# A change to a kernel

A Trainium2 kernel in raw Bass. Each change is traced through the code before it is run; then its result is given, and at the end why.

## The inputs

From the reference program:

~~~python
kernel_name = 'mk_adj_resnorm_d2_adj_r2_7dd7e8'
~~~

The reference program's inputs, by name, type and shape:

~~~text
x: float32 [64, 128, 128]
adj: float32 [64, 128, 128]
nodemask: float32 [64, 128]
L0_gnn_W1: float32 [5, 128, 256]
L0_gnn_b1: float32 [5, 256]
L0_gnn_W2: float32 [5, 256, 128]
L0_gnn_b2: float32 [5, 128]
L0_gnn_fusion_w: float32 [5]
L1_gnn_weight: float32 [5, 128, 128]
L1_gnn_w_ih: float32 [384, 128]
L1_gnn_w_hh: float32 [384, 128]
L1_gnn_b_ih: float32 [384]
L1_gnn_b_hh: float32 [384]
~~~

## The kernel

This version passes the check below.

~~~python
import concourse.bass as bass
from concourse import mybir
from contextlib import ExitStack
B, N, D = 64, 128, 128
GROUPS = [list(range(25)), [0, 1, 2, 3, 4, 5, 6, 7, 8], [0, 9, 10, 11, 12, 13, 14],
          [6, 7, 8, 12, 13, 14], [3, 4, 5, 9, 10, 11]]
NG = len(GROUPS)
FN = 25
HID = 256
HC = HID // 128
LAYERS = 5
GATES = 3 * D
EPS = 1e-5
CB = 16
CHUNKS = B // CB
SB = 4
SLOTS = CB // SB
COLS = SB * N
STEPS = LAYERS * SLOTS
TILES = [(0, 4, b) for b in range(0, CB, 4)] + [(1, 8, 0), (1, 8, 8)] + [(g, 16, 0) for g in (2, 3, 4)]
NT = len(TILES)
ROWS = [len(GROUPS[g]) * k for g, k, _ in TILES]
TA = [t for t in range(NT) if TILES[t][0] == 0]
TB = [t for t in range(NT) if TILES[t][0] != 0]
OFF = {}
for half in (TA, TB):
    at = 0
    for t in half:
        OFF[t] = at
        at += ROWS[t]
COLS_A, COLS_B = sum(ROWS[t] for t in TA), sum(ROWS[t] for t in TB)
def runs(nodes):
    out = []
    for i, v in enumerate(nodes):
        if out and v == out[-1][1] + out[-1][2]:
            out[-1][2] += 1
        else:
            out.append([i, v, 1])
    return [tuple(r) for r in out]
class Window:
    def __init__(self, sg, l, slot, turn, out, enter=False, stats1=None, apply1=None, stats2=None, apply2=None):
        self.sg, self.l, self.slot, self.turn, self.out, self.enter = sg, l, slot, turn, out, enter
        self.stats1, self.apply1, self.stats2, self.apply2 = stats1, apply1, stats2, apply2
        self.feed = out == "step" or enter
        self.k = sg * STEPS + l * SLOTS + slot
        self.prev = (slot - 1) % SLOTS
        self.old = (slot - 2) % SLOTS
        self.visit = sg * SLOTS + slot - 2
        self.turned = sg * (STEPS - SLOTS) + l * SLOTS + slot - 2
        self.batch = (self.visit + SLOTS) * SB if enter else sg * CB + self.old * SB
def opening(sg, first=False):
    return Window(sg, 0, 0, None if first else "leave", None if first else "leave", enter=not first)
def supergroup(eng, sg, first=False, more=True):
    left, coming = (sg - 1) * SLOTS, (sg + 1) * SLOTS
    for slot in range(1, SLOTS):
        yield Window(sg, 0, slot, "step", "step" if slot >= 2 else None if first else "leave",
                     enter=slot == 1 and not first,
                     stats2=(left, 0) if slot == 2 and not first else None,
                     apply2=(left, 0) if slot == 3 and not first else None)
    with eng.Fori(1, LAYERS - 1) as l:
        for slot in range(SLOTS):
            yield Window(sg, l, slot, "step", "step",
                         stats1=coming + l - 1 if slot == 0 and more else None,
                         apply1=coming + l - 1 if slot == 1 and more else None,
                         stats2=(left + l, l) if slot == 2 and not first else None,
                         apply2=(left + l, l) if slot == 3 and not first else None)
    for slot in range(SLOTS):
        yield Window(sg, LAYERS - 1, slot, "leave" if slot else "step", "leave" if slot >= 2 else "step",
                     enter=more and slot >= 2,
                     stats1=coming + 3 if slot == 0 and more else None,
                     apply1=coming + 3 if slot == 1 and more else None,
                     stats2=None if more or slot < 3 else (sg * SLOTS, 0))
def windows(eng):
    yield opening(0, first=True)
    yield from supergroup(eng, 0, first=True)
    yield opening(1)
    with eng.Fori(1, CHUNKS - 1) as sg:
        yield from supergroup(eng, sg)
        yield opening(sg + 1)
    yield from supergroup(eng, CHUNKS - 1, more=False)
    yield None
def build(nc, x, adj, nodemask, W1, b1, W2, b2, fusion_w, weight, w_ih, w_hh, b_ih, b_hh, out):
    f32, f32r = mybir.dt.float32, mybir.dt.float32r
    ALU, ACT, AX = mybir.AluOpType, mybir.ActivationFunctionType, mybir.AxisListType
    ctx = ExitStack()
    with ctx:
        ctx.enter_context(nc.allow_non_contiguous_dma(reason="small rows of the adjacency"))
        def sb(name, shape, dt=f32):
            return ctx.enter_context(nc.sbuf_tensor(name, shape, dt))
        def sem(name):
            return ctx.enter_context(nc.semaphore(name))
        xn = sb("xn", [128, B, D])
        an = sb("an", [128, B, N])
        ident = sb("ident", [128, 128])
        w1 = sb("w1", [128, NG, HID])
        w2 = sb("w2", [128, NG, HC, D])
        rows = sb("rows", [NG * HC + NG + 6, 128])
        biasc = sb("biasc", [128, NG * HC + NG + 6])
        maskr = sb("maskr", [B, N])
        maskc = sb("maskc", [128, B])
        wh = sb("wh", [128, 2, GATES], f32r)
        wf = sb("wf", [128, LAYERS, 2, GATES], f32r)
        wcur = sb("wcur", [128, 2, GATES], f32r)
        gb = sb("gb", [128, 2])
        fw = sb("fw", [128, NG])
        fmx = sb("fmx", [128, 1])
        fsum = sb("fsum", [128, 1])
        fb2 = sb("fb2", [128, NG])
        ac = sb("ac", [128, CHUNKS, NT, FN])
        member = sb("member", [128, NT, FN])
        unit = sb("unit", [128, NT, FN])
        ksel = {k: sb(f"ksel{k}", [128, k]) for k in (4, 8, 16)}
        deg = sb("deg", [128, CHUNKS, NT])
        zero = sb("zero", [128, CHUNKS, NT])
        dinv = sb("dinv", [128, CHUNKS, NT])
        half = sb("half", [128, CHUNKS * NT])
        tile_data = sb("tile_data", [128, 2 * NT * D])
        xt = tile_data[:, 0:NT * D].rearrange("p (t d) -> p t d", t=NT)
        s2 = tile_data[:, NT * D:].rearrange("p (t d) -> p t d", t=NT)
        bda = sb("bda", [128, COLS_A])
        bdb = sb("bdb", [128, COLS_B])
        na = sb("na", [128, COLS_A])
        nb = sb("nb", [128, COLS_B])
        ya = sb("ya", [128, COLS_A])
        yb = sb("yb", [128, COLS_B])
        ha = sb("ha", [128, HC, COLS_A])
        hb = sb("hb", [128, HC, COLS_B])
        fused = sb("fused", [128, CB * FN + 128])
        part = sb("part", [128, COLS_B])
        hT = sb("hT", [128, SLOTS, COLS])
        hhi = sb("hhi", [128, SLOTS, COLS], f32r)
        hlo = sb("hlo", [128, SLOTS, COLS], f32r)
        nat = sb("nat", [128, SLOTS, SB, D])
        ghi = sb("ghi", [128, SLOTS, COLS], f32r)
        glo = sb("glo", [128, SLOTS, COLS], f32r)
        rg = sb("rg", [128, 2, COLS])
        zg = sb("zg", [128, 2, COLS])
        cg = sb("cg", [128, 2, COLS])
        ng = sb("ng", [128, 2, COLS])
        dg = sb("dg", [128, 2, COLS])
        wir = rg[:, 0, 0:GATES].rearrange("p (c d) -> p c d", c=3)
        whr = rg[:, 1, 0:GATES].rearrange("p (c d) -> p c d", c=3)
        wl = zg[:].rearrange("p o (l d) -> p (o l) d", d=D)[:, 0:LAYERS, :]
        wlt = cg[:].rearrange("p o (l d) -> p (o l) d", d=D)[:, 0:LAYERS, :]
        wit = ng[:, 0, 0:GATES]
        yo = tile_data[:, 0:SLOTS * SB * D].rearrange("p (b d) -> p b d", d=D)
        st1, ag1, rs1, nm1 = sb("st1", [128, SB, 6]), sb("ag1", [128, SB, 2]), sb("rs1", [128, SB]), sb("nm1", [128, SB])
        st2, ag2, rs2, nm2 = sb("st2", [128, SB, 6]), sb("ag2", [128, SB, 2]), sb("rs2", [128, SB]), sb("nm2", [128, SB])
        P = [ctx.enter_context(nc.psum_tensor(f"p{i}", [128, 512], f32)) for i in range(8)]
        PR, PH, PZ, PI, PT, PX = P[:6]
        PG = P[6:8]
        def b1c(g, c):
            return biasc[:, g * HC + c:g * HC + c + 1]
        BI = NG * HC + NG
        bin_, bhn = biasc[:, BI + 2:BI + 3], biasc[:, BI + 5:BI + 6]
        (w_in, wl_in, st_in, ac_in, xt_in, xa_in) = map(sem, ("w_in", "wl_in", "st_in", "ac_in", "xt_in", "xa_in"))
        ident_ok, ac_zero, dve_c, pool_c, exp_ok = map(sem, ("ident_ok", "ac_zero", "dve_c", "pool_c", "exp_ok"))
        prep_t, prep_a, prep_v, prep_f, prep_hi, prep_lo, fw_ok, b_ok = map(sem, (
            "prep_t", "prep_a", "prep_v", "prep_f", "prep_hi", "prep_lo", "fw_ok", "b_ok"))
        deg_ok, pow_ok, am_ok, bd_ok = map(sem, ("deg_ok", "pow_ok", "am_ok", "bd_ok"))
        t_ps, y_ps, h_ps, s_ps, o_ps, f_ps = map(sem, ("t_ps", "y_ps", "h_ps", "s_ps", "o_ps", "f_ps"))
        na_ok, nb_ok, ya_ok, yb_ok, ha_ok, hb_ok, sa_ok, sb_ok, oa_ok, ob_ok, fused_ok, x_ok, a_ok = map(sem, (
            "na_ok", "nb_ok", "ya_ok", "yb_ok", "ha_ok", "hb_ok", "sa_ok", "sb_ok", "oa_ok", "ob_ok", "fused_ok", "x_ok", "a_ok"))
        r_ps, i_ps, z_ps, T_ps, X_ps, F_ps, G_ps = map(sem, ("r_ps", "i_ps", "z_ps", "T_ps", "X_ps", "F_ps", "G_ps"))
        r_ok, z_ok, n_ok, t1_ok, c_ok, d_ok, e_ok, h_ok = map(sem, ("r_ok", "z_ok", "n_ok", "t1_ok", "c_ok", "d_ok", "e_ok", "h_ok"))
        hi_ok, lo_ok, nat_ok, ghi_ok, glo_ok, wcur_ok, hTx_ok = map(sem, (
            "hi_ok", "lo_ok", "nat_ok", "ghi_ok", "glo_ok", "wcur_ok", "hTx_ok"))
        bn1, ln1_st, ln1_rs, ln1_ok, x2_ok, sum_ok, bn2, ln2_st, ln2_rs, ln2_ok, out_ok = map(sem, (
            "bn1", "ln1_st", "ln1_rs", "ln1_ok", "x2_ok", "sum_ok", "bn2", "ln2_st", "ln2_rs", "ln2_ok", "out_ok"))
        yo_free, gathered, dev1, dev2 = map(sem, ("yo_free", "gathered", "dev1", "dev2"))
        waited = sem("waited")
        block = ctx.enter_context(nc.Block())
        def tile_rows(dram, c, t):
            g, k, b0 = TILES[t]
            for i, v, n in runs(GROUPS[g]):
                yield i * k, n * k, dram[bass.ds(c * CB + b0, k), v:v + n, :].rearrange("k n d -> n k d")
        def load_chunk(eng, c):
            for dst, src in ((xn, x), (an, adj)):
                for b in (0, CB // 2):
                    eng.dma_start(dst[:, bass.ds(c * CB + b, CB // 2), :],
                                  src[bass.ds(c * CB + b, CB // 2), :, :].rearrange("b n d -> n b d")).then_inc(xa_in, 16)
        def group_cols(g):
            mine = [t for t in TB if TILES[t][0] == g]
            return OFF[mine[0]], OFF[mine[-1]] + ROWS[mine[-1]]
        ADDS = sum(len(runs(GROUPS[TILES[t][0]])) for t in TB)
        N_RUNS = sum(len(runs(GROUPS[g])) for g, _, _ in TILES)
        @block.sync
        def _(sp):
            sp.wait_ge(ac_zero, 1)
            for c in range(CHUNKS):
                for t in range(NT):
                    for r0, n, src in tile_rows(adj, c, t):
                        sp.dma_start(ac[r0:r0 + n, c, t, :], src[:, :, 0:FN]).then_inc(ac_in, 16)
                if c == 0:
                    for t in range(NT):
                        for r0, n, src in tile_rows(x, 0, t):
                            sp.dma_start(xt[r0:r0 + n, t, :], src).then_inc(xt_in, 16)
            with sp.Fori(1, CHUNKS) as c:
                sp.wait_ge(xa_in, 64 * c)
                load_chunk(sp, c)
                sp.wait_ge(y_ps, 2 * c)
                for t in range(NT):
                    for r0, n, src in tile_rows(x, c, t):
                        sp.dma_start(xt[r0:r0 + n, t, :], src).then_inc(xt_in, 16)
            sp.sem_inc(yo_free, SLOTS)
            with sp.Fori(0, CHUNKS) as sg:
                for slot in range(SLOTS):
                    v = sg * SLOTS + slot
                    sp.wait_ge(ln2_ok, v + 1)
                    sp.dma_start(out[bass.ds(v * SB, SB), :, :].rearrange("b n d -> n b d"),
                                 yo[:, slot * SB:(slot + 1) * SB, :]).then_inc(out_ok, 16)
                    sp.wait_ge(out_ok, 16 * (v + 1))
                    sp.sem_inc(yo_free, 1)
            sp.wait_ge(out_ok, 16 * (B // SB))
        def wait_alone(eng, signal, value):
            eng.wait_ge(signal, value)
            eng.sem_inc(waited, 1)
        def counter(eng, signal):
            n = [0]
            def link(ins):
                n[0] += 1
                ins.then_inc(signal, 1)
                eng.wait_ge(signal, n[0])
            return link
        @block.gpsimd
        def _(pool):
            link = counter(pool, pool_c)
            link(nc.gpsimd.memset(ident[:], 0.0))
            nc.gpsimd.affine_select(out=ident[:], in_=ident[:], compare_op=ALU.not_equal, fill=1.0, base=0,
                                    pattern=[[-1, 128]], channel_multiplier=1).then_inc(ident_ok, 1)
            nc.gpsimd.memset(ac[:], 0.0).then_inc(ac_zero, 1)
            nc.gpsimd.memset(fused[:], 0.0)
            link(nc.gpsimd.memset(half[:], -0.5))
            pool.wait_ge(deg_ok, 1)
            nc.gpsimd.tensor_tensor(dinv[:].rearrange("p c t -> p (c t)"), deg[:].rearrange("p c t -> p (c t)"),
                                    half[:], ALU.pow).then_inc(pow_ok, 1)
            def spread(c):
                last = None
                for t0, nt, pieces in ((0, 4, [(0, 0, 1, 25)]), (4, 2, [(0, 0, 1, 9)]), (6, 1, [(0, 0, 1, 1), (1, 9, 1, 6)]),
                                       (7, 1, [(0, 6, 2, 3)]), (8, 1, [(0, 3, 2, 3)])):
                    k, r, o = TILES[t0][1], ROWS[t0], OFF[t0]
                    dst = bda if t0 == 0 else bdb
                    am = ac[0:r, bass.ds(c, 1), t0:t0 + nt, :].rearrange("p o t m -> p (o t) m")
                    for i, v, s, n in pieces:
                        src = am[:, :, v:v + n] if s == 1 else am[:, 0, v:v + 12].rearrange("p (s m) -> p s m", s=2)[:, :, 0:n]
                        a = nt * s
                        d = dst[0:r, o + i * k:o + i * k + a * n * k].rearrange("p (a m k) -> p a m k", a=a, k=k)
                        last = nc.gpsimd.tensor_tensor(
                            d, src.unsqueeze(3).to_broadcast([r, a, n, k]),
                            ksel[k][0:r, :].unsqueeze(1).unsqueeze(1).to_broadcast([r, a, n, k]), ALU.mult)
                last.then_inc(bd_ok, 1)
            def gather(c):
                pool.wait_ge(oa_ok, c + 1)
                pool.wait_ge(ob_ok, c + 1)
                f = fused[:, 0:CB * FN].rearrange("p (b n) -> p b n", n=FN)
                n_add = 0
                for t in TB:
                    g, k, b0 = TILES[t]
                    for i, v, n in runs(GROUPS[g]):
                        d = f[:, b0:b0 + k, v:v + n]
                        s = part[:, OFF[t] + i * k:OFF[t] + (i + n) * k].rearrange("p (n k) -> p k n", k=k)
                        if n_add:
                            pool.wait_ge(gathered, ADDS * c + n_add)
                        n_add += 1
                        last = nc.gpsimd.tensor_tensor(d, d, s, ALU.add).then_inc(gathered, 1)
                pool.wait_ge(gathered, ADDS * c + ADDS)
                pool.sem_inc(fused_ok, 1)
            pool.wait_ge(am_ok, 1)
            spread(0)
            with pool.Fori(0, CHUNKS - 1) as c:
                pool.wait_ge(t_ps, 2 * c + 2)
                spread(c + 1)
                gather(c)
            gather(CHUNKS - 1)
            def deviation(ag, rs, nm, done, visit):
                nc.gpsimd.tensor_scalar(rs, ag[:, :, 1], EPS, 1.0, ALU.add, ALU.mult).then_inc(done, 1)
                nc.gpsimd.tensor_scalar(nm, ag[:, :, 0], -1.0, 0.0, ALU.mult, ALU.add).then_inc(done, 1)
                pool.wait_ge(done, 3 * visit + 1)
                nc.gpsimd.tensor_tensor(rs, rs, half[:, 0:SB], ALU.pow).then_inc(done, 1)
                pool.wait_ge(done, 3 * visit + 3)
                return nc.gpsimd.tensor_tensor(nm, nm, rs, ALU.mult)
            def deviation1(visit):
                if not isinstance(visit, int) or visit:
                    pool.wait_ge(ln1_ok, visit)
                wait_alone(pool, ln1_st, visit + 1)
                deviation(ag1, rs1[:], nm1[:], dev1, visit).then_inc(ln1_rs, 1)
            def deviation2(visit):
                wait_alone(pool, ln2_st, visit + 1)
                deviation(ag2, rs2[:], nm2[:], dev2, visit).then_inc(ln2_rs, 1)
            for slot in range(SLOTS):
                deviation1(slot)
            for w in windows(pool):
                if w:
                    pool.wait_ge(n_ok, w.k + 1)
                    nc.gpsimd.tensor_tensor(dg[:, w.slot % 2, :], hT[:, w.slot, :], ng[:, w.slot % 2, :],
                                            ALU.subtract).then_inc(d_ok, 1)
                    if w.stats1 is not None:
                        deviation1(w.stats1)
                    if w.stats2:
                        deviation2(w.stats2[0])
                else:
                    for slot in range(1, SLOTS):
                        deviation2((CHUNKS - 1) * SLOTS + slot)
        @block.scalar
        def _(act):
            for i, (name, src) in enumerate((("b1", b1.rearrange("g (c h) -> (g c) h", c=HC)), ("b2", b2),
                                             ("b_ih", b_ih.rearrange("(c h) -> c h", h=128)),
                                             ("b_hh", b_hh.rearrange("(c h) -> c h", h=128)))):
                r0 = (0, NG * HC, NG * HC + NG, NG * HC + NG + 3)[i]
                act.dma_start(rows[r0:r0 + src.shape[0], :], src).then_inc(w_in, 16)
            act.dma_start(maskr[:], nodemask).then_inc(w_in, 16)
            act.dma_start(fw[:], fusion_w.partition_broadcast(128)).then_inc(w_in, 16)
            act.dma_start(wir, w_ih.rearrange("(c e) d -> e c d", c=3)).then_inc(wl_in, 16)
            act.dma_start(whr, w_hh.rearrange("(c e) d -> e c d", c=3)).then_inc(wl_in, 16)
            act.dma_start(wl, weight.rearrange("l c e -> c l e")).then_inc(wl_in, 16)
            act.dma_start(w1[:], W1.rearrange("g d h -> d g h")).then_inc(st_in, 16)
            act.dma_start(w2[:], W2.rearrange("g (c h) d -> h g c d", c=HC)).then_inc(st_in, 16)
            load_chunk(act, 0)
            act.wait_ge(fw_ok, 1)
            nc.scalar.activation(fw[:], fw[:], ACT.Exp, bias=fmx[:], accum_out=fsum[:]).then_inc(exp_ok, 1)
            act.wait_ge(prep_t, 1)
            nc.scalar.copy(wit, P[0][:, 0:GATES])
            act.wait_ge(prep_t, 2)
            nc.scalar.copy(wh[:, 0, :], P[1][:, 0:GATES]).then_inc(prep_hi, 1)
            act.wait_ge(prep_t, 3)
            nc.scalar.copy(wlt[:, 0:4, :], P[2][:].rearrange("p (l d) -> p l d", l=4))
            act.wait_ge(prep_t, 4)
            nc.scalar.copy(wlt[:, 4, :], P[3][:, 0:128])
            nc.scalar.copy(maskc[:], P[3][:, 256:256 + B])
            nc.scalar.copy(biasc[:], P[3][:, 128:128 + NG * HC + NG + 6]).then_inc(prep_a, 1)
            for l in range(LAYERS):
                act.wait_ge(prep_f, l + 1)
                nc.scalar.copy(wf[:, l, 0, :], P[(4 + l) % 8][:, 0:GATES]).then_inc(prep_hi, 1)
            act.wait_ge(b_ok, 1)
            with act.Fori(0, CHUNKS) as c:
                act.wait_ge(t_ps, 2 * c + 1)
                for t in TA:
                    r, o = ROWS[t], OFF[t]
                    dv = dinv[0:r, bass.ds(c, 1), t:t + 1].rearrange("p o t -> p (o t)")
                    last = nc.scalar.activation(na[0:r, o:o + r], P[0][0:r, o:o + r], ACT.Identity, scale=dv)
                last.then_inc(na_ok, 1)
                act.wait_ge(y_ps, 2 * c + 1)
                nc.scalar.copy(ya[:], P[2][:, 0:COLS_A]).then_inc(ya_ok, 1)
                for h in range(HC):
                    act.wait_ge(h_ps, 4 * c + 1 + h)
                    nc.scalar.activation(ha[:, h, :], P[4 + h][:, 0:COLS_A], ACT.Relu, bias=b1c(0, h)).then_inc(ha_ok, 1)
                act.wait_ge(s_ps, 3 * c + 1)
                nc.scalar.copy(s2[0:ROWS[0], 0:4, :], P[0][0:ROWS[0], :].rearrange("p (t d) -> p t d", t=4)).then_inc(sa_ok, 1)
                act.wait_ge(o_ps, 2 * c + 1)
                nc.scalar.activation(fused[:, 0:CB * FN].rearrange("p (t k n) -> p t n k", t=4, n=FN),
                                     P[3][:, 0:COLS_A].rearrange("p (t n k) -> p t n k", t=4, n=FN),
                                     ACT.Relu, bias=fb2[:, 0:1], scale=fw[:, 0:1]).then_inc(oa_ok, 1)
                act.wait_ge(o_ps, 2 * c + 2)
                for g in range(1, NG):
                    a, b = group_cols(g)
                    last = nc.scalar.activation(part[:, a:b], P[4][:, a:b], ACT.Relu, bias=fb2[:, g:g + 1], scale=fw[:, g:g + 1])
                last.then_inc(ob_ok, 1)
            def aggregated(m, s, par):
                act.wait_ge(G_ps, m + 1)
                nc.scalar.copy(ghi[:, s, :], PG[par][:]).then_inc(ghi_ok, 1)
            def norm1(visit):
                act.wait_ge(ln1_rs, visit + 1)
                for q in range(SB):
                    xq = xn[:, bass.ds(visit * SB + q, 1), :].rearrange("p o d -> p (o d)")
                    last = nc.scalar.activation(xq, xq, ACT.Identity, bias=nm1[:, q:q + 1], scale=rs1[:, q:q + 1])
                last.then_inc(ln1_ok, 1)
            def norm2(visit, slot):
                act.wait_ge(ln2_rs, visit + 1)
                for q in range(SB):
                    yq = yo[:, bass.ds(slot * SB + q, 1), :].rearrange("p o d -> p (o d)")
                    last = nc.scalar.activation(yq, yq, ACT.Identity, bias=nm2[:, q:q + 1], scale=rs2[:, q:q + 1])
                last.then_inc(ln2_ok, 1)
            for s in range(SLOTS):
                norm1(s)
            for s in range(SLOTS):
                act.wait_ge(X_ps, s + 1)
                nc.scalar.copy(hT[:, s, :], PX[:])
                nc.scalar.copy(hhi[:, s, :], PX[:]).then_inc(hi_ok, 1)
                aggregated(s, s, s % 2)
            for w in windows(act):
                if w:
                    k, s, p = w.k, w.slot, w.slot % 2
                    act.wait_ge(r_ps, k + 1)
                    nc.scalar.activation(rg[:, p, :], PR[:], ACT.Sigmoid, bias=gb[:, 0:1]).then_inc(r_ok, 1)
                    if w.out == "step":
                        act.wait_ge(T_ps, w.turned + 1)
                        nc.scalar.copy(nat[:, w.old], PT[:].rearrange("p (b d) -> p b d", b=SB)).then_inc(nat_ok, 1)
                    if w.enter:
                        act.wait_ge(X_ps, w.visit + SLOTS + 1)
                        nc.scalar.copy(hT[:, w.old, :], PX[:])
                        nc.scalar.copy(hhi[:, w.old, :], PX[:]).then_inc(hi_ok, 1)
                    if w.turn == "step":
                        act.wait_ge(h_ok, k)
                        nc.scalar.copy(hhi[:, w.prev, :], hT[:, w.prev, :]).then_inc(hi_ok, 1)
                    act.wait_ge(z_ps, k + 1)
                    nc.scalar.activation(zg[:, p, :], PZ[:], ACT.Sigmoid, bias=gb[:, 1:2]).then_inc(z_ok, 1)
                    act.wait_ge(c_ok, k + 1)
                    nc.scalar.activation(ng[:, p, :], cg[:, p, :], ACT.Tanh, bias=bin_).then_inc(n_ok, 1)
                    if w.feed:
                        aggregated(k + 2, w.old, s % 2)
                    if w.apply1 is not None:
                        norm1(w.apply1)
                    if w.apply2:
                        norm2(*w.apply2)
                else:
                    for slot in range(SLOTS):
                        norm2((CHUNKS - 1) * SLOTS + slot, slot)
        @block.vector
        def _(dve):
            link = counter(dve, dve_c)
            TT, TS, STT = nc.vector.tensor_tensor, nc.vector.tensor_scalar, nc.vector.scalar_tensor_tensor
            link(nc.vector.memset(member[:], 0.0))
            link(nc.vector.memset(unit[:], 0.0))
            dve.wait_ge(ident_ok, 1)
            for t, (g, k, _) in enumerate(TILES):
                for i, v, n in runs(GROUPS[g]):
                    nc.vector.memset(member[:, t, v:v + n], 1.0)
                    nc.vector.reduce_sum(unit[:, t, v:v + n],
                                         ident[:, i * k:(i + n) * k].rearrange("p (n k) -> p n k", k=k), AX.X)
            for k in ksel:
                last = nc.vector.reduce_sum(ksel[k][:], ident[:].rearrange("p (n k) -> p k n", k=k), AX.X)
            link(last)
            dve.wait_ge(w_in, 16 * 6)
            nc.vector.tensor_reduce(fmx[:], fw[:], AX.X, ALU.max, negate=True).then_inc(fw_ok, 1)
            dve.wait_ge(ac_in, 16 * N_RUNS * CHUNKS)
            flat = ac[:].rearrange("p c t m -> p c (t m)")
            def every(a):
                return a[:].rearrange("p t m -> p (t m)").unsqueeze(1).to_broadcast([128, CHUNKS, NT * FN])
            link(TT(flat, flat, every(member), ALU.mult))
            link(TT(flat, flat, every(unit), ALU.add))
            link(nc.vector.reduce_sum(deg[:], ac[:], AX.X))
            link(TS(zero[:], deg[:], 0.0, None, ALU.is_equal))
            TT(deg[:], deg[:], zero[:], ALU.add).then_inc(deg_ok, 1)
            link(TS(zero[:], zero[:], -1.0, 1.0, ALU.mult, ALU.add))
            dve.wait_ge(pow_ok, 1)
            link(TT(dinv[:], dinv[:], zero[:], ALU.mult))
            TT(ac[:], ac[:], dinv[:].unsqueeze(3).to_broadcast([128, CHUNKS, NT, FN]), ALU.mult).then_inc(am_ok, 1)
            dve.wait_ge(exp_ok, 1)
            link(nc.vector.reciprocal(fsum[:], fsum[:]))
            link(TS(fw[:], fw[:], fsum[:], None, ALU.mult))
            dve.wait_ge(prep_hi, 1)
            TT(wh[:, 1, :], P[1][:, 0:GATES], wh[:, 0, :], ALU.subtract)
            dve.wait_ge(prep_a, 1)
            TT(gb[:], biasc[:, BI:BI + 2], biasc[:, BI + 3:BI + 5], ALU.add)
            TT(fb2[:], biasc[:, NG * HC:BI], fw[:], ALU.mult).then_inc(b_ok, 1)
            for l in range(LAYERS):
                dve.wait_ge(prep_hi, l + 2)
                TT(wf[:, l, 1, :], P[(4 + l) % 8][:, 0:GATES], wf[:, l, 0, :], ALU.subtract).then_inc(prep_lo, 1)
            with dve.Fori(0, CHUNKS) as c:
                dve.wait_ge(t_ps, 2 * c + 2)
                for t in TB:
                    r, o = ROWS[t], OFF[t]
                    dv = dinv[0:r, bass.ds(c, 1), t:t + 1].rearrange("p o t -> p (o t)")
                    last = TS(nb[0:r, o:o + r], P[1][0:r, o:o + r], dv, None, ALU.mult)
                last.then_inc(nb_ok, 1)
                dve.wait_ge(y_ps, 2 * c + 2)
                nc.vector.tensor_copy(yb[:], P[3][:, 0:COLS_B]).then_inc(yb_ok, 1)
                for h in range(HC):
                    dve.wait_ge(h_ps, 4 * c + 3 + h)
                    for g in range(1, NG):
                        a, b = group_cols(g)
                        last = TS(hb[:, h, a:b], P[6 + h][:, a:b], b1c(g, h), 0.0, ALU.add, ALU.max)
                    last.then_inc(hb_ok, 1)
                dve.wait_ge(s_ps, 3 * c + 2)
                nc.vector.tensor_copy(s2[0:ROWS[4], 4:6, :], P[1][0:ROWS[4], 0:256].rearrange("p (t d) -> p t d", t=2))
                dve.wait_ge(s_ps, 3 * c + 3)
                nc.vector.tensor_copy(s2[0:ROWS[6], 6, :], P[2][0:ROWS[6], 0:128])
                nc.vector.tensor_copy(s2[0:ROWS[7], 7:9, :], P[2][0:ROWS[7], 128:384].rearrange("p (t d) -> p t d", t=2)).then_inc(sb_ok, 1)
                dve.wait_ge(xa_in, 64 * c + 64)
                ab = an[:, bass.ds(c * CB, CB), :]
                TS(ab, ab, 0.0, None, ALU.not_equal).then_inc(a_ok, 1)
                for q in range(4):
                    dve.wait_ge(f_ps, 4 * c + q + 1)
                    xq = xn[0:FN, bass.ds(c * CB + q * 4, 4), :]
                    TT(xq, xq, P[(5, 6, 7, 2)[q]][0:FN, :].rearrange("p (b d) -> p b d", b=4), ALU.add).then_inc(x_ok, 1)
            def end_step(k, s):
                dve.wait_ge(d_ok, k)
                TT(dg[:, s % 2, :], zg[:, s % 2, :], dg[:, s % 2, :], ALU.mult).then_inc(e_ok, 1)
                dve.wait_ge(e_ok, k)
                TT(hT[:, s, :], ng[:, s % 2, :], dg[:, s % 2, :], ALU.add).then_inc(h_ok, 1)
            def norm1(visit, b):
                for q in range(SB):
                    last = nc.vector.bn_stats(st1[:, q, :], xn[:, bass.ds(b + q, 1), :].rearrange("p o d -> p (o d)"))
                last.then_inc(bn1, 1)
                wait_alone(dve, bn1, visit + 1)
                for q in range(SB):
                    last = nc.vector.bn_aggr(ag1[:, q, :], st1[:, q, :])
                last.then_inc(ln1_st, 1)
            def settle(s, b, ready):
                wait_alone(dve, ln1_ok, ready)
                nc.vector.tensor_copy(nat[:, s], xn[:, bass.ds(b, SB), :]).then_inc(x2_ok, 1)
            def lo_state(m, s, src):
                dve.wait_ge(hi_ok, m + 1)
                TT(hlo[:, s, :], src, hhi[:, s, :], ALU.subtract).then_inc(lo_ok, 1)
            def lo_neighbours(m, s, par):
                dve.wait_ge(ghi_ok, m + 1)
                TT(glo[:, s, :], PG[par][:], ghi[:, s, :], ALU.subtract).then_inc(glo_ok, 1)
            def leave(visit, slot, bank):
                dve.wait_ge(F_ps, visit + 1)
                dve.wait_ge(yo_free, visit + 1)
                for q in range(SB):
                    b = visit * SB + q
                    last = STT(yo[:, slot * SB + q, :], bank[:, q * D:(q + 1) * D], maskc[:, bass.ds(b, 1)],
                               xn[:, bass.ds(b, 1), :].rearrange("p o d -> p (o d)"), ALU.mult, ALU.add)
                last.then_inc(sum_ok, 1)
            def norm2(visit, slot):
                if isinstance(visit, int):
                    if visit:
                        wait_alone(dve, ln2_st, visit)
                else:
                    wait_alone(dve, yo_free, visit + SLOTS)
                dve.wait_ge(sum_ok, visit + 1)
                for q in range(SB):
                    last = nc.vector.bn_stats(st2[:, q, :], yo[:, bass.ds(slot * SB + q, 1), :].rearrange("p o d -> p (o d)"))
                last.then_inc(bn2, 1)
                wait_alone(dve, bn2, visit + 1)
                if isinstance(visit, int) and visit:
                    wait_alone(dve, ln2_ok, visit)
                for q in range(SB):
                    last = nc.vector.bn_aggr(ag2[:, q, :], st2[:, q, :])
                last.then_inc(ln2_st, 1)
            def layer_weights(l):
                nc.vector.tensor_copy(wcur[:], wf[:, bass.ds(l, 1)].rearrange("p o h e -> p (o h) e")).then_inc(wcur_ok, 1)
            dve.wait_ge(x_ok, 4 * CHUNKS)
            layer_weights(0)
            for s in range(SLOTS):
                if s:
                    dve.wait_ge(ln1_ok, s)
                norm1(s, s * SB)
            for s in range(SLOTS):
                settle(s, s * SB, s + 1)
            for s in range(SLOTS):
                lo_state(s, s, PX[:])
                lo_neighbours(s, s, s % 2)
            for w in windows(dve):
                if w:
                    k, s, p = w.k, w.slot, w.slot % 2
                    if w.enter:
                        dve.wait_ge(G_ps, k - 1)
                        settle(w.old, w.batch, w.visit + SLOTS + 1)
                    dve.wait_ge(r_ok, k + 1)
                    STT(cg[:, p, :], PH[:], bhn, rg[:, p, :], ALU.add, ALU.mult).then_inc(t1_ok, 1)
                    dve.wait_ge(i_ps, k + 1)
                    dve.wait_ge(t1_ok, k + 1)
                    TT(cg[:, p, :], cg[:, p, :], PI[:], ALU.add).then_inc(c_ok, 1)
                    if w.turn:
                        end_step(k, w.prev)
                    if w.out == "leave":
                        leave(w.visit, w.old, PT)
                    if w.stats1 is not None:
                        dve.wait_ge(ln1_ok, w.stats1)
                        norm1(w.stats1, w.stats1 * SB)
                    if w.stats2:
                        norm2(*w.stats2)
                    if w.enter:
                        lo_state(k + 2, w.old, PX[:])
                    if w.turn == "step":
                        lo_state(k + 3, w.prev, hT[:, w.prev, :])
                    last_layer = isinstance(w.l, int) and w.l == LAYERS - 1
                    if s == SLOTS - 1 and not (last_layer and not w.enter):
                        wait_alone(dve, z_ps, k + 1)
                        layer_weights(0 if last_layer else w.l + 1)
                    if w.feed:
                        lo_neighbours(k + 2, w.old, s % 2)
                else:
                    last = B // SB - 1
                    leave(last - 1, SLOTS - 2, PT)
                    norm2(last - 2, SLOTS - 3)
                    end_step(B // SB * LAYERS, SLOTS - 1)
                    norm2(last - 1, SLOTS - 2)
                    leave(last, SLOTS - 1, PX)
                    norm2(last, SLOTS - 1)
        @block.tensor
        def _(pe):
            MM, TR = nc.tensor.matmul, nc.tensor.transpose
            pe.wait_ge(ident_ok, 1)
            pe.wait_ge(wl_in, 48)
            for i in range(3):
                last = TR(P[0][:, i * 128:(i + 1) * 128], wir[:, i, :], ident[:])
            last.then_inc(prep_t, 1)
            for i in range(3):
                last = TR(P[1][:, i * 128:(i + 1) * 128], whr[:, i, :], ident[:])
            last.then_inc(prep_t, 1)
            for l in range(4):
                last = TR(P[2][:, l * 128:(l + 1) * 128], wl[:, l, :], ident[:])
            last.then_inc(prep_t, 1)
            TR(P[3][:, 0:128], wl[:, 4, :], ident[:])
            pe.wait_ge(w_in, 16 * 6)
            nr = NG * HC + NG + 6
            TR(P[3][:, 128:128 + nr], rows[:], ident[0:nr, 0:nr])
            TR(P[3][:, 256:256 + B], maskr[:], ident[0:B, 0:B]).then_inc(prep_t, 1)
            pe.wait_ge(prep_a, 1)
            for l in range(LAYERS):
                MM(P[(4 + l) % 8][:, 0:GATES], wlt[:, l, :], wit, start=True, stop=True).then_inc(prep_f, 1)
            pe.wait_ge(st_in, 32)
            pe.wait_ge(prep_lo, LAYERS)
            with pe.Fori(0, CHUNKS) as c:
                pe.wait_ge(bd_ok, c + 1)
                for half, bd, bank in ((TA, bda, 0), (TB, bdb, 1)):
                    for t in half:
                        r, o = ROWS[t], OFF[t]
                        last = TR(P[bank][0:r, o:o + r], bd[0:r, o:o + r], ident[0:r, 0:r])
                    last.then_inc(t_ps, 1)
                pe.wait_ge(xt_in, 16 * N_RUNS * (c + 1))
                pe.wait_ge(nb_ok, c + 1)
                for half, nn, bank, ready in ((TA, na, 2, na_ok), (TB, nb, 3, None)):
                    if ready:
                        pe.wait_ge(ready, c + 1)
                    for t in half:
                        r, o = ROWS[t], OFF[t]
                        last = MM(P[bank][:, o:o + r], xt[0:r, t, :], nn[0:r, o:o + r], start=True, stop=True)
                    last.then_inc(y_ps, 1)
                pe.wait_ge(ya_ok, c + 1)
                for h in range(HC):
                    MM(P[4 + h][:, 0:COLS_A], w1[:, 0, h * 128:(h + 1) * 128], ya[:], start=True, stop=True).then_inc(h_ps, 1)
                pe.wait_ge(yb_ok, c + 1)
                for h in range(HC):
                    for g in range(1, NG):
                        a, b = group_cols(g)
                        last = MM(P[6 + h][:, a:b], w1[:, g, h * 128:(h + 1) * 128], yb[:, a:b], start=True, stop=True)
                    last.then_inc(h_ps, 1)
                def second(tiles, hid, bank):
                    for i, t in enumerate(tiles):
                        g, r, o = TILES[t][0], ROWS[t], OFF[t]
                        for h in range(HC):
                            last = MM(P[bank][0:r, i * D:(i + 1) * D], hid[:, h, o:o + r], w2[:, g, h, :],
                                      start=(h == 0), stop=(h == HC - 1))
                    last.then_inc(s_ps, 1)
                pe.wait_ge(ha_ok, 2 * c + 2)
                second(TA, ha, 0)
                pe.wait_ge(hb_ok, 2 * c + 2)
                second(TB[0:2], hb, 1)
                second(TB[2:5], hb, 2)
                for half, nn, bank, ready in ((TA, na, 3, sa_ok), (TB, nb, 4, sb_ok)):
                    pe.wait_ge(ready, c + 1)
                    for t in half:
                        r, o = ROWS[t], OFF[t]
                        last = MM(P[bank][:, o:o + r], s2[0:r, t, :], nn[0:r, o:o + r], start=True, stop=True)
                    last.then_inc(o_ps, 1)
                pe.wait_ge(fused_ok, c + 1)
                for q in range(4):
                    for i in range(4):
                        b = 4 * q + i
                        last = TR(P[(5, 6, 7, 2)[q]][:, i * D:(i + 1) * D], fused[:, b * FN:b * FN + 128], ident[:])
                    last.then_inc(f_ps, 1)
            def turn(bank, src):
                for q in range(SB):
                    last = TR(bank[:, q * 128:(q + 1) * 128], src(q), ident[:])
                return last
            def aggregate(s, b, par):
                for q in range(SB):
                    last = MM(PG[par][:, q * N:(q + 1) * N], nat[:, s, q, :],
                              an[:, bass.ds(b + q, 1), :].rearrange("p o n -> p (o n)"), start=True, stop=True)
                last.then_inc(G_ps, 1)
            def product(bank, w, g, xhi, xlo, start, stop):
                cols = slice(g * D, (g + 1) * D)
                MM(bank[:], w[:, 0, cols], xhi, start=start, stop=False)
                MM(bank[:], w[:, 0, cols], xlo, start=False, stop=False)
                return MM(bank[:], w[:, 1, cols], xhi, start=False, stop=stop)
            pe.wait_ge(a_ok, CHUNKS)
            for s in range(SLOTS):
                pe.wait_ge(x2_ok, s + 1)
                if s:
                    pe.wait_ge(lo_ok, s)
                turn(PX, lambda q: nat[:, s, q, :]).then_inc(X_ps, 1)
                if s >= 2:
                    pe.wait_ge(glo_ok, s - 1)
                aggregate(s, s * SB, s % 2)
            for w in windows(pe):
                if w:
                    k, s = w.k, w.slot
                    xhi, xlo = hhi[:, s, :], hlo[:, s, :]
                    pe.wait_ge(hi_ok, k + 1)
                    pe.wait_ge(lo_ok, k + 1)
                    if w.turn:
                        pe.wait_ge(r_ok, k)
                    product(PR, wh, 0, xhi, xlo, True, False)
                    if w.turn:
                        pe.wait_ge(t1_ok, k)
                    product(PH, wh, 2, xhi, xlo, True, True)
                    if w.turn:
                        pe.wait_ge(z_ok, k)
                    product(PZ, wh, 1, xhi, xlo, True, False)
                    if w.out:
                        pe.wait_ge(h_ok, k - 1)
                        if w.out == "leave" and not (isinstance(w.visit, int) and w.visit == 0):
                            pe.wait_ge(sum_ok, w.visit)
                        if w.out == "step" and s == 2 and isinstance(w.l, int) and w.l == 0 and not (
                                isinstance(w.sg, int) and w.sg == 0):
                            pe.wait_ge(sum_ok, w.visit)
                        turn(PT, lambda q: hT[:, w.old, q * 128:(q + 1) * 128]).then_inc(T_ps if w.out == "step" else F_ps, 1)
                    if w.enter:
                        pe.wait_ge(x2_ok, w.visit + SLOTS + 1)
                        pe.wait_ge(lo_ok, k + 2)
                        turn(PX, lambda q: nat[:, w.old, q, :]).then_inc(X_ps, 1)
                    if s == 0:
                        pe.wait_ge(wcur_ok, w.sg * LAYERS + w.l + 1)
                    pe.wait_ge(ghi_ok, k + 1)
                    pe.wait_ge(glo_ok, k + 1)
                    xhi, xlo = ghi[:, s, :], glo[:, s, :]
                    product(PR, wcur, 0, xhi, xlo, False, True).then_inc(r_ps, 1)
                    if w.turn:
                        pe.wait_ge(c_ok, k)
                    product(PI, wcur, 2, xhi, xlo, True, True).then_inc(i_ps, 1)
                    product(PZ, wcur, 1, xhi, xlo, False, True).then_inc(z_ps, 1)
                    if w.feed:
                        if w.out == "step":
                            pe.wait_ge(nat_ok, w.turned + 1)
                        aggregate(w.old, w.batch, s % 2)
                else:
                    for slot, bank in ((SLOTS - 2, PT), (SLOTS - 1, PX)):
                        pe.wait_ge(h_ok, STEPS * CHUNKS - SLOTS + slot + 1)
                        pe.wait_ge(sum_ok, (CHUNKS - 1) * SLOTS + slot - 1 if bank is PX else B // SB - 2)
                        turn(bank, lambda q: hT[:, slot, q * 128:(q + 1) * 128]).then_inc(F_ps, 1)
_INS = ["x", "adj", "nodemask", "L0_gnn_W1", "L0_gnn_b1", "L0_gnn_W2", "L0_gnn_b2", "L0_gnn_fusion_w",
        "L1_gnn_weight", "L1_gnn_w_ih", "L1_gnn_w_hh", "L1_gnn_b_ih", "L1_gnn_b_hh"]
def kernel(**inputs):
    import numpy as _np
    import concourse.bacc as _bacc
    from concourse import mybir as _mybir
    from concourse.bass_utils import run_bass_kernel_spmd as _run
    nc = _bacc.Bacc("TRN2", target_bir_lowering=False, num_devices=1)
    arrays, args = {}, []
    for name in _INS:
        a = _np.ascontiguousarray(inputs[name])
        arrays[f"in_{name}_dram"] = a
        args.append(nc.dram_tensor(f"in_{name}_dram", a.shape, _mybir.dt.from_np(a.dtype), kind="ExternalInput").ap())
    args.append(nc.dram_tensor("out_0_dram", (B, N, D), _mybir.dt.float32, kind="ExternalOutput").ap())
    build(nc, *args)
    r = _run(nc, [arrays], core_ids=[0])
    return r.results[0]["out_0_dram"]
~~~

## The check

Each version is built for the chip and then run in the instruction-level simulator with its race detector on. The run must end, and the outputs must be finite and agree with the reference within bounds. A version can fail by a data race, a semaphore race, a deadlock, NaN or inf, wrong values, a read of memory that it has not written, or a refusal by the build. The simulator fills memory that was never written with NaN and refuses most reads of bytes that still belong to an earlier tile.

## Change 1, to the kernel above

~~~diff
--- before.py
+++ after.py
@@ -358,18 +358,27 @@
             def aggregated(m, s, par):
                 act.wait_ge(G_ps, m + 1)
                 nc.scalar.copy(ghi[:, s, :], PG[par][:]).then_inc(ghi_ok, 1)
-            def norm1(visit):
-                act.wait_ge(ln1_rs, visit + 1)
-                for q in range(SB):
+            def norm1(visit, part=range(SB)):
+                if 0 in part:
+                    act.wait_ge(ln1_rs, visit + 1)
+                for q in part:
                     xq = xn[:, bass.ds(visit * SB + q, 1), :].rearrange("p o d -> p (o d)")
                     last = nc.scalar.activation(xq, xq, ACT.Identity, bias=nm1[:, q:q + 1], scale=rs1[:, q:q + 1])
-                last.then_inc(ln1_ok, 1)
-            def norm2(visit, slot):
-                act.wait_ge(ln2_rs, visit + 1)
-                for q in range(SB):
+                if SB - 1 in part:
+                    last.then_inc(ln1_ok, 1)
+            def norm2(visit, slot, part=range(SB)):
+                if 0 in part:
+                    act.wait_ge(ln2_rs, visit + 1)
+                for q in part:
                     yq = yo[:, bass.ds(slot * SB + q, 1), :].rearrange("p o d -> p (o d)")
                     last = nc.scalar.activation(yq, yq, ACT.Identity, bias=nm2[:, q:q + 1], scale=rs2[:, q:q + 1])
-                last.then_inc(ln2_ok, 1)
+                if SB - 1 in part:
+                    last.then_inc(ln2_ok, 1)
+            def apply(w, part):
+                if w.apply1 is not None:
+                    norm1(w.apply1, part)
+                if w.apply2:
+                    norm2(*w.apply2, part)
             for s in range(SLOTS):
                 norm1(s)
             for s in range(SLOTS):
@@ -380,28 +389,30 @@
             for w in windows(act):
                 if w:
                     k, s, p = w.k, w.slot, w.slot % 2
-                    act.wait_ge(r_ps, k + 1)
-                    nc.scalar.activation(rg[:, p, :], PR[:], ACT.Sigmoid, bias=gb[:, 0:1]).then_inc(r_ok, 1)
+                    if w.enter:
+                        act.wait_ge(G_ps, k - 1)
+                        wait_alone(act, ln1_ok, w.visit + SLOTS + 1)
+                        nc.scalar.activation(nat[:, w.old], xn[:, bass.ds(w.batch, SB), :], ACT.Identity).then_inc(x2_ok, 1)
                     if w.out == "step":
                         act.wait_ge(T_ps, w.turned + 1)
                         nc.scalar.copy(nat[:, w.old], PT[:].rearrange("p (b d) -> p b d", b=SB)).then_inc(nat_ok, 1)
+                    act.wait_ge(r_ps, k + 1)
+                    nc.scalar.activation(rg[:, p, :], PR[:], ACT.Sigmoid, bias=gb[:, 0:1]).then_inc(r_ok, 1)
+                    apply(w, range(2))
                     if w.enter:
                         act.wait_ge(X_ps, w.visit + SLOTS + 1)
+                        nc.scalar.copy(hhi[:, w.old, :], PX[:]).then_inc(hi_ok, 1)
                         nc.scalar.copy(hT[:, w.old, :], PX[:])
-                        nc.scalar.copy(hhi[:, w.old, :], PX[:]).then_inc(hi_ok, 1)
-                    if w.turn == "step":
-                        act.wait_ge(h_ok, k)
-                        nc.scalar.copy(hhi[:, w.prev, :], hT[:, w.prev, :]).then_inc(hi_ok, 1)
                     act.wait_ge(z_ps, k + 1)
                     nc.scalar.activation(zg[:, p, :], PZ[:], ACT.Sigmoid, bias=gb[:, 1:2]).then_inc(z_ok, 1)
                     act.wait_ge(c_ok, k + 1)
                     nc.scalar.activation(ng[:, p, :], cg[:, p, :], ACT.Tanh, bias=bin_).then_inc(n_ok, 1)
                     if w.feed:
                         aggregated(k + 2, w.old, s % 2)
-                    if w.apply1 is not None:
-                        norm1(w.apply1)
-                    if w.apply2:
-                        norm2(*w.apply2)
+                    if w.turn == "step":
+                        act.wait_ge(h_ok, k)
+                        nc.scalar.copy(hhi[:, w.prev, :], hT[:, w.prev, :]).then_inc(hi_ok, 1)
+                    apply(w, range(2, SB))
                 else:
                     for slot in range(SLOTS):
                         norm2((CHUNKS - 1) * SLOTS + slot, slot)
@@ -535,9 +546,8 @@
             for w in windows(dve):
                 if w:
                     k, s, p = w.k, w.slot, w.slot % 2
-                    if w.enter:
-                        dve.wait_ge(G_ps, k - 1)
-                        settle(w.old, w.batch, w.visit + SLOTS + 1)
+                    if w.out == "leave":
+                        leave(w.visit, w.old, PT)
                     dve.wait_ge(r_ok, k + 1)
                     STT(cg[:, p, :], PH[:], bhn, rg[:, p, :], ALU.add, ALU.mult).then_inc(t1_ok, 1)
                     dve.wait_ge(i_ps, k + 1)
@@ -545,8 +555,6 @@
                     TT(cg[:, p, :], cg[:, p, :], PI[:], ALU.add).then_inc(c_ok, 1)
                     if w.turn:
                         end_step(k, w.prev)
-                    if w.out == "leave":
-                        leave(w.visit, w.old, PT)
                     if w.stats1 is not None:
                         dve.wait_ge(ln1_ok, w.stats1)
                         norm1(w.stats1, w.stats1 * SB)
@@ -554,14 +562,14 @@
                         norm2(*w.stats2)
                     if w.enter:
                         lo_state(k + 2, w.old, PX[:])
-                    if w.turn == "step":
-                        lo_state(k + 3, w.prev, hT[:, w.prev, :])
                     last_layer = isinstance(w.l, int) and w.l == LAYERS - 1
                     if s == SLOTS - 1 and not (last_layer and not w.enter):
                         wait_alone(dve, z_ps, k + 1)
                         layer_weights(0 if last_layer else w.l + 1)
                     if w.feed:
                         lo_neighbours(k + 2, w.old, s % 2)
+                    if w.turn == "step":
+                        lo_state(k + 3, w.prev, hT[:, w.prev, :])
                 else:
                     last = B // SB - 1
                     leave(last - 1, SLOTS - 2, PT)
~~~

### Trace

1. Hunks in order.
 - ACT `norm1`/`norm2` take `part`; `apply` is new. They touch xn, yo, nm/rs, ln1_ok and ln2_ok.
 - ACT window: on enter it now fills `nat[:, w.old]` from xn and raises x2_ok. The nat copy from PT moves ahead of the r sigmoid. Half of the norms run after r. On enter, hhi is copied from PX before hT. The hhi[prev] copy moves behind `aggregated`.
 - DVE window: `settle` is gone and `leave` (PT, yo, sum_ok) comes first.
 - DVE: `leave` is removed from its old place.
 - DVE: `lo_state(k + 3)` (hlo, lo_ok) moves behind `lo_neighbours`.

2. Split norms. `range(2)` contains 0, so it waits for ln1_rs. `range(2, SB)` contains 3, so it increments. Each visit still has one wait and one increment. Can Pool overwrite nm1/rs1 between the halves? `deviation1(visit)` waits for ln1_ok at visit, which comes after the second half of visit-1. For norm2, DVE holds back ln2_st by `yo_free, visit + SLOTS` or by `ln2_ok, visit`. The former needs the store of visit-1, which follows its ln2_ok. Both hold. ACT is strict FIFO per the Trainium skill's PSUM page, so the increment on q=3 also stands behind q=0 and q=1.

3. Can the first half, now ahead of z, block? apply1 sits in slot 1 and its statistics in slot 0. The slot 0 DVE and Pool work needs n_ok of slot 0 and older ln1_ok. Likewise apply2 is in slot 3 and stats2 in slot 2. Neither producer needs z of the applying window, so no cycle forms.

4. New nat fill. Enter windows are layer 4 slots 2 and 3, the opening, and layer 0 slot 1. For sg=0, layer 4, slot 2: k=18, visit=0, old=0, batch=16, and the ln1_ok wait is for 5. The norms of visits 4 to 7 run at layers 1 to 4, slot 1, so ln1_ok is already 8. At slot 3 the wait is 6, in opening(1) 7, and at slot 1 of sg=1 it is 8. For the last entry into chunk 3, visit=11 and the wait is 16, also reached. Each value covers the xn batch read: visit 4 is b=16..19.

5. WAR on nat[old]. The last reader is `aggregate` with m=k-2, in PE window k-4. `act.wait_ge(G_ps, k - 1)` is exactly its count (17 for k=18), and the PX transposes of nat precede it on PE. For the step copy, ACT waited for the same G_ps in its own `aggregated` of window k-4. Closed. The operands are both [128, 4, 128] fp32 in SBUF. Identity without a bias already stands in the `na` line. No enter window has out "step", so nat is written once per window.

6. x2_ok now has two incrementing engines: DVE gives 1 to 4 in setup, ACT gives 5 onward. Could an ACT increment meet a PE setup wait? ACT's first is at k=18, after its r_ps waits of earlier windows. PE raises r_ps only after all four `x2_ok, s + 1` waits. The sets are ordered. At k=18 PE waits for 0+4+1=5, the first ACT increment.

7. Does ACT waiting on T_ps before r create a cycle? PE emits T in window k after h_ok k-1, r_ok k, t1_ok k and z_ok k, all from window k-1 or earlier. T comes before r_ps. The enter fill needs only old counts, and PE needs x2_ok only before the PX transposes. No cycle.

8. DVE `leave` first: F_ps visit+1 comes from PE in the same window, after h_ok k-1 (DVE window k-1), lo_ok k+1 (older), z_ok k, and sum_ok visit (the previous leave). Nothing from DVE window k is needed. yo_free: visit 4 at sg=1, layer 4, slot 2 needs 5, so visit 0 must be stored. Its norm2 ran in layer 0 of sg=1. Visit 7 needs visit 3, normalised in layer 3. PT is next overwritten under a sum_ok wait.

9. The moved hhi[prev]. The hi_ok order stays enter (index k+2), then prev (k+3). The lo_ok order is the same. PE in window k+1 needs index k+1, which comes from window k-2 by the step path or k-1 by the enter path. ACT's `h_ok, k` is met by DVE `end_step`, ahead of `lo_neighbours`. `aggregated(k + 2)` waits for PE's aggregate of window k, which needs nat_ok already given. DVE then waits for hi_ok k+4. Closed.

10. The old `h_ok, k` wait stood before the z sigmoid. Who now protects zg[p], read by `end_step(k-1)` in DVE window k-1? Every window from k=2 has `out`, so PE waits for `h_ok, k - 1` before z_ps k+1. For k=0 and 1 no earlier `end_step` has read it. rg[p] is held by PE's t1_ok wait. ng[p] is held by c_ok k+1, which follows DVE window k-1. Closed.

11. Enter now has hhi with hi_ok, then hT without an increment. Can PE overwrite PX in the next enter window while ACT still reads it? PE first waits for `z_ok, k` (that is, k+1 from this window), raised after the hT copy in FIFO order. Pool's read of hT[old] at window k+2 follows n_ok k+3. The F transposes reading the old hT precede X_ps on PE. Bytes are ordered.

12. PX bank: DVE `lo_state(k + 2, w.old, PX[:])` waits for hi_ok, which no longer covers ACT's hT read of PX. Is that read ordered otherwise? r_ok precedes it, and i_ps does not depend on it. So two reads of one bank are unordered. The Trainium skill's PSUM page says ACT and DVE reads colliding on one bank and quadrant raise an error. Neither is a write, so no data order is broken; only actual overlap would matter.
 Timing: X_ps precedes r_ps on PE, and no enter window has an apply. After r, ACT needs two 512-column PSUM reads, about 0.57 us each by the cost table, roughly 1.15 us. DVE after r_ok does two 512-column cg operations (about 0.66 us each at 1x), the second behind its wait for i_ps, then does two `end_step` operations. That is over 2 us before `lo_state`. In layer 4 slot 2 the same holds, as `leave` now runs before r_ok. Overlap is not expected, though no semaphore forbids it.

13. Removed `settle` in windows: its G_ps wait guarded only nat. hlo[old] was last read by PE in window k-2, covered by i_ps k+1. hlo[prev] was read in window k-1, also covered. wcur is still behind `z_ps, k + 1`.

14. Weighing: counts, cycles and byte hazards close. The riskiest new write is ACT's nat fill, closed by `act.wait_ge(G_ps, k - 1)` and the ln1_ok wait. What remains is the read against read on bank PX, possible only if the check demands order between two reads. The forecast is a pass, with a bank conflict as the likeliest failure.

Verdict before the run: it passes the check (chance of passing: 72 in 100).

### Result

The version failed with a data race.

~~~text
PsumBankConflict: PSUM bank conflict (core 0): DVE READ(p5) and the earlier Activation READ(p5) both use PSUM bank 5, partitions 0-31, and nothing orders them: the earlier instruction is Activation instruction #229 and engine DVE is only synchronized with Activation instructions through #228.
Prior Instruction I-1086 : ACT TensorCopy out=[dt.float32@hT_set:[[2048, 128], [1, 512]]] in=[dt.float32@p5_set:[[512, 128], [1, 512]]] 
Current Instruction I-2268 : DVE TensorTensor wait:S[hi_ok]>=21 out=[dt.float32r@hlo_set:[[2048, 128], [1, 512]]] in=[dt.float32@p5_set:[[512, 128], [1, 512]], dt.float32r@hhi_set:[[2048, 128], [1, 512]]] op=AluOpType.subtract  update:S[lo_ok]++1
~~~

## Trying a fix

Step 12 found this fault: the Activation #229 read of `p5` (`PX`) into `hT` now follows the `hhi` copy, likely #228, whose `hi_ok` count of 21 (k=18) releases DVE's `lo_state`. A repair must make that increment cover both reads; restoring the two-line order does so.

~~~diff
--- before.py
+++ after.py
@@ -402,6 +402,6 @@
                     if w.enter:
                         act.wait_ge(X_ps, w.visit + SLOTS + 1)
+                        nc.scalar.copy(hT[:, w.old, :], PX[:])
                         nc.scalar.copy(hhi[:, w.old, :], PX[:]).then_inc(hi_ok, 1)
-                        nc.scalar.copy(hT[:, w.old, :], PX[:])
                     act.wait_ge(z_ps, k + 1)
                     nc.scalar.activation(zg[:, p, :], PZ[:], ACT.Sigmoid, bias=gb[:, 1:2]).then_inc(z_ok, 1)
~~~

With `hT` copied first, the `hi_ok` increment on the `hhi` copy follows both ACT reads of `PX`, so DVE's wait for k+3 covers them. Counts stay unchanged, and neither copy needs anything from `lo_state`, so no cycle appears. The remaining risk is a second fault hidden behind this one, in the `nat` fill or the early `leave`; their waits close on recounting, so a pass is likely. Chance of passing: 88 in 100.

The patched version passed the check.

The pass confirms that with the `hT` copy first, the `hi_ok` increment orders both `PX` reads before DVE's; it was not run on a chip. This cures the fault. It gives up only the earlier release of `hi_ok`, ahead of the `hT` copy. The forecast's "neither copy needs anything from `lo_state`" holds for that window's call: `X_ps` stands behind PE's `lo_ok, k + 2`, which earlier calls supply. The "must" before the patch is too strong: by the code, a DVE wait for `z_ok, k + 1`, raised behind the `hT` copy, would also order the reads.

## Why change 1 failed

The deciding rule, in the check and in the Trainium skill's PSUM page, is that accesses of two engines to one bank and quadrant need an order, reads against reads included. Before the change the increment stood on the second `PX` read in ACT's FIFO, so it covered both.

On a chip the hazard is real: by that page, overlapping reads raise `PSUM_COLLISION` and can return wrong data. Whether they overlap at this timing is not run.

The trace in hindsight. Step 12 found the exact pair and then dismissed it. It had cited the page's collision rule, yet wrote "Neither is a write, so no data order is broken; only actual overlap would matter" and let estimated durations stand in for a semaphore.

The check looks for accesses that nothing orders, whatever their estimated times. The printed lines and the page's rule sufficed to foresee the failure.

Step 14 repeated the error by making a certain missing order "possible only if the check demands order between two reads" and forecasting a pass. Step 11's "Bytes are ordered" holds for PE's overwrite of `PX`, through `z_ok, k`, but says nothing of DVE's read. Step 5's "window k-4" does not fit the step copies at k=2 to 5: there the wait is in the setup loop's `aggregated`, which gives the same order. The pass of the patched version shows no second fault behind this one.

To carry over. When accesses to one PSUM bank and quadrant are moved around a semaphore increment, check that what another engine waits for before it touches them still covers the last of these accesses, by that increment or by another; a read against a read needs that order, and estimated timing does not supply it.
